# A change to a kernel

A Trainium2 kernel in Tile. Each change is traced through the code before it is run; then its result is given, and at the end why.

## The inputs

From the reference program:

~~~python
kernel_name = 'mk_xattn_seq_d4_seqx_r4_7b808c'
~~~

The reference program's inputs, by name, type and shape:

~~~text
x: float32 [8, 256, 512]
ctx_2048: float32 [8, 256, 512]
mask_1x1xSxS2_fc1: float32 [1, 1, 256, 256]
mask_Bx1xSxS2_ff1: float32 [8, 1, 256, 256]
L0_xattn_Wqkv0: float32 [3072, 256]
L0_xattn_Wqkv1: float32 [3072, 256]
L0_xattn_Winj0: float32 [3072, 256]
L0_xattn_Winj1: float32 [3072, 256]
L0_xattn_Wo: float32 [256, 1024]
L0_xattn_bo: float32 [256]
L0_xattn_r_w_bias: float32 [16, 64]
L1_xattn_ln1_w: float32 [512]
L1_xattn_ln1_b: float32 [512]
L1_xattn_ln2_w: float32 [512]
L1_xattn_ln2_b: float32 [512]
L1_xattn_maa_x: float32 [512]
L1_xattn_maa_w: float32 [512]
L1_xattn_maa_k: float32 [512]
L1_xattn_maa_v: float32 [512]
L1_xattn_maa_r: float32 [512]
L1_xattn_maa_g: float32 [512]
L1_xattn_maa_w1: float32 [512, 160]
L1_xattn_maa_w2: float32 [5, 32, 512]
L1_xattn_time_decay: float32 [512]
L1_xattn_decay_w1: float32 [512, 64]
L1_xattn_decay_w2: float32 [64, 512]
L1_xattn_faaaa: float32 [32, 16, 1]
L1_xattn_Wr: float32 [512, 512]
L1_xattn_Wk: float32 [512, 512]
L1_xattn_Wv: float32 [512, 512]
L1_xattn_Wg: float32 [512, 512]
L1_xattn_Wo: float32 [512, 512]
L1_xattn_gn_w: float32 [512]
L1_xattn_gn_b: float32 [512]
L1_xattn_fmaa_k: float32 [512]
L1_xattn_fmaa_r: float32 [512]
L1_xattn_fWk: float32 [512, 512]
L1_xattn_fWr: float32 [512, 512]
L1_xattn_fWv: float32 [512, 512]
L2_xattn_ln1_s: float32 [512]
L2_xattn_ln1_b: float32 [512]
L2_xattn_w_qkv: float32 [512, 1536]
L2_xattn_b_qkv: float32 [1536]
L2_xattn_w_ao: float32 [512, 512]
L2_xattn_b_ao: float32 [512]
L2_xattn_ln2_s: float32 [512]
L2_xattn_ln2_b: float32 [512]
L2_xattn_w_q: float32 [512, 512]
L2_xattn_b_q: float32 [512]
L2_xattn_w_kv: float32 [512, 1024]
L2_xattn_b_kv: float32 [1024]
L2_xattn_w_co: float32 [512, 512]
L2_xattn_b_co: float32 [512]
L2_xattn_ln3_s: float32 [512]
L2_xattn_ln3_b: float32 [512]
L2_xattn_w1: float32 [512, 2048]
L2_xattn_b1: float32 [2048]
L2_xattn_w2: float32 [2048, 512]
L2_xattn_b2: float32 [512]
L3_xattn_theta_w: float32 [128, 256]
L3_xattn_theta_b: float32 [128]
L3_xattn_phi_w: float32 [128, 256]
L3_xattn_phi_b: float32 [128]
L3_xattn_g_w: float32 [128, 256]
L3_xattn_g_b: float32 [128]
L3_xattn_w_w: float32 [256, 128]
L3_xattn_w_b: float32 [256]
L3_xattn_bn_gamma: float32 [256]
L3_xattn_bn_beta: float32 [256]
L3_xattn_bn_mean: float32 [256]
L3_xattn_bn_var: float32 [256]
~~~

## The kernel

This version passes the check below. Parts that the changes do not touch are left out, as marked.

~~~python
from contextlib import ExitStack
import numpy as np
import concourse.bass as bass
import concourse.tile as tile
from concourse import mybir
from concourse._compat import with_exitstack
from concourse.masks import make_identity
F32 = mybir.dt.float32
AF = mybir.ActivationFunctionType
ALU = mybir.AluOpType
AX = mybir.AxisListType
PSUM = bass.MemoryType.PSUM
P = 128
B, S, D = 8, 256, 512
ST = S // P
CT = D // P
EPS = 1e-5
PVEC = [
    ("bo", 2), ("rwb", 8),
    ("ln1_w", 4), ("ln1_b", 4), ("ln2_w", 4), ("ln2_b", 4),
    ("maa_x", 4), ("maa_w", 4), ("maa_k", 4), ("maa_v", 4), ("maa_r", 4), ("maa_g", 4),
    ("time_decay", 4), ("faaaa", 4), ("gn_w", 4), ("gn_b", 4), ("fmaa_k", 4), ("fmaa_r", 4),
# ... lines 23 to 26 left out
NPV = sum(n for _, n in PVEC)
# ... lines 28 to 31 left out
RVEC = [("a_bv", 512), ("a_bo", 512), ("c_bv", 512), ("c_bo", 512), ("b2", 512), ("pg_b", 256)]
NRV = sum(n for _, n in RVEC)
# ... lines 34 to 39 left out
def layernorm_T(g, wk, pool, ps_mm, xb, w_col, b_col, dst, off):
    nc = g.nc
    stats = pool.tile([P, ST, 6], F32, tag="ln_stats", name="ln_stats")
    mv = pool.tile([P, ST, 2], F32, tag="ln_mv", name="ln_mv")
    rstd = pool.tile([P, ST], F32, tag="ln_rstd", name="ln_rstd")
    for st in range(ST):
        nc.vector.bn_stats(stats[:, st, :], xb[:, st, :])
        nc.vector.bn_aggr(mv[:, st, :], stats[:, st, :])
    nc.scalar.activation(rstd, mv[:, :, 1], AF.Sqrt, bias=g.eps)
    nc.vector.reciprocal(rstd, rstd)
    xn = wk.tile([P, ST, D], F32, tag="xn", name="xn", bufs=3)
    for st in range(ST):
        nc.vector.tensor_scalar(
            xn[:, st, :], xb[:, st, :], mv[:, st, 0:1], rstd[:, st : st + 1],
            ALU.subtract, ALU.mult,
        )
    for c2 in range(CT // 2):
        tp = ps_mm.tile([P, 2, S], F32, tag="mm", name="ln_tp", bufs=3)
        for j in range(2):
            ct = 2 * c2 + j
            for st in range(ST):
                nc.tensor.transpose(
                    tp[:, j, st * P : (st + 1) * P], xn[:, st, ct * P : (ct + 1) * P], g.ident
                )
        for j in range(2):
            ct = 2 * c2 + j
            nc.scalar.activation(
                dst[:, ct, off : off + S], tp[:, j, :], AF.Identity,
                bias=g.pv(b_col, ct), scale=g.pv(w_col, ct),
            )
class Filler:
    def __init__(self):
        self.at = {}
    def put(self, slot, fn):
        self.at.setdefault(slot, []).append(fn)
    def run(self, slot):
        for fn in self.at.pop(slot, ()):
            fn()
def stage_l0(g, pools):
    nc, X, I = g.nc, g.X, g.I
    DH, NP, L = 64, 8, D
    wp, wk, sm, ps = pools("l0w", 1), pools("l0", 2), pools("l0s", 4), g.psum("l0p")
    Wqk = {}
    Wv = [wp.tile([P, 4, ST, 512], F32, name=f"wv{h}") for h in range(2)]
    WoT = wp.tile([P, NP, S], F32, name="WoT")
    us = {}
    def load_u(b):
        nc.sync.dma_start(out=X[:, b], in_=I["x"][b].rearrange("(k p) l -> p k l", p=P))
        us[b] = wk.tile([P, ST, L], F32, tag="u", name="u", bufs=2)
        nc.sync.dma_start(out=us[b], in_=I["ctx"][b].rearrange("(k p) l -> p k l", p=P))
    def load_w(b, pr):
        Wqk[b, pr] = wk.tile([P, 4, 2, ST, P], F32, tag="wqk", name="wqk", bufs=4)
        nc.sync.dma_start(out=Wqk[b, pr], in_=I["wqk"][pr])
# ... lines 93 to 100 left out
    ones = wp.tile([P, P], F32, name="ones")
    nc.vector.memset(ones, 1.0 / S)
    qs, ks, vs, avs, sms, pts = {}, {}, {}, {}, {}, {}
    n_ev = 0
    def evac(dst, src):
        nonlocal n_ev
        if n_ev % 2:
            nc.scalar.copy(dst, src)
        else:
            nc.vector.tensor_copy(dst, src)
        n_ev += 1
    def qk(b, pr, t):
        zb, u = X[:, b], us[b]
        pp = ps.tile([P, L], F32, tag="mm", name="qkp", bufs=3)
# ... lines 115 to 122 left out
        if t == 0:
            q = qs[b, pr] = wk.tile([P, L], F32, tag="q", name="q", bufs=2)
            nc.vector.tensor_scalar(q, pp, g.pv("rwb", pr), 1.0 / DH ** 0.5, ALU.add, ALU.mult)
        else:
            k_ = ks[b, pr] = wk.tile([P, L], F32, tag="k", name="k", bufs=2)
            nc.scalar.copy(k_, pp)
    def v(b, half, lt):
        if lt == 0:
            vs[b, half] = wk.tile([P, 4, 512], F32, tag="vT", name="vT", bufs=2)
        zb, u = X[:, b], us[b]
        m0 = 2 * (lt // 2)
        vp = ps.tile([P, 512], F32, tag="mm", name="vp", bufs=3)
        for i, src in enumerate((zb, u)):
# ... lines 136 to 141 left out
    def scores(b, pr, hf):
        out = []
        for j in range(2):
            it = 2 * hf + j
            ic = slice(it * P, (it + 1) * P)
            sp = ps.tile([P, 2, L], F32, tag="s", name="sp", bufs=2)
# ... lines 148 to 152 left out
            nmax = sm.tile([P, 2], F32, tag="nmax", name="nmax")
            nc.vector.tensor_reduce(nmax, sp, AX.X, ALU.max, negate=True)
            pe = wk.tile([P, 2, L], F32, tag="pe", name="pe", bufs=4)
            ssum = sm.tile([P, 2], F32, tag="ssum", name="ssum")
# ... lines 157 to 161 left out
            rinv = sm.tile([P, 2], F32, tag="rinv", name="rinv")
# ... lines 163 to 169 left out
    def transposes(b, pr, hf):
        pes = sms.pop((b, pr, hf))
        out = []
        for h in range(2):
            pt = wk.tile([P, 4, 2, P], F32, tag="pt", name="pt", bufs=3)
            for j2 in range(2):
                tp = ps.tile([P, 2, 2, P], F32, tag="mm", name="tp", bufs=3)
# ... lines 177 to 185 left out
    def values(b, pr, hf):
        pt = pts.pop((b, pr, hf))
        if hf == 0:
            avs[b, pr, 0] = ps.tile([P, L], F32, tag="av", name="av", bufs=1)
        av = avs[b, pr, 0]
# ... lines 191 to 199 left out
        if hf == 1:
            a = avs[b, pr] = wk.tile([P, L], F32, tag="av_sb", name="av_sb", bufs=8)
            nc.vector.tensor_copy(a, av)
    def out_proj(b, mt):
        zb = X[:, b]
        op = ps.tile([P, L], F32, tag="mm", name="op", bufs=3)
        for p in range(NP):
            nc.tensor.matmul(
                op, lhsT=WoT[:, p, mt * P : (mt + 1) * P], rhs=avs[b, p],
                start=(p == 0), stop=(p == NP - 1),
            )
        nc.vector.scalar_tensor_tensor(
            zb[:, mt, :], op, g.pv("bo", mt), zb[:, mt, :], ALU.add, ALU.add
        )
    sqs = {}
    def norm_mean(b):
        zb = X[:, b]
        mp = ps.tile([P, L], F32, tag="mm", name="mp", bufs=3)
        for k in range(ST):
            nc.tensor.matmul(mp, lhsT=ones, rhs=zb[:, k, :], start=(k == 0), stop=(k == ST - 1))
        sqs[b] = wk.tile([P, ST, L], F32, tag="sq", name="sq", bufs=1)
        for k in range(ST):
            nc.vector.tensor_tensor(zb[:, k, :], zb[:, k, :], mp, ALU.subtract)
            nc.gpsimd.tensor_tensor(sqs[b][:, k, :], zb[:, k, :], zb[:, k, :], ALU.mult)
    def norm_var(b):
        zb = X[:, b]
        vp = ps.tile([P, L], F32, tag="mm", name="vp", bufs=3)
        for k in range(ST):
            nc.tensor.matmul(vp, lhsT=ones, rhs=sqs[b][:, k, :], start=(k == 0), stop=(k == ST - 1))
        rs = wk.tile([P, L], F32, tag="rs", name="rs", bufs=1)
        nc.scalar.activation(rs, vp, AF.Sqrt, bias=g.eps)
        nc.vector.reciprocal(rs, rs)
        for k in range(ST):
            nc.gpsimd.tensor_tensor(zb[:, k, :], zb[:, k, :], rs, ALU.mult)
    def slot(b, pr, hf):
        return (b * NP + pr) * 2 + hf
    fill = Filler()
    for b in range(B):
# ... lines 238 to 252 left out
        fill.put(slot(b + 1, 3, 0), lambda b=b: norm_var(b))
    every = [(b, pr, hf) for b in range(B) for pr in range(NP) for hf in range(2)]
    qk(0, 0, 0)
    qk(0, 0, 1)
# ... lines 257 to 261 left out
    for n, at in enumerate(every):
# ... lines 263 to 271 left out
def proj_T(g, ps, w, src, emit):
    for c2 in range(CT // 2):
        pp = ps.tile([P, 2, S], F32, tag="mm", name="proj", bufs=3)
        for j in range(2):
            o = (2 * c2 + j) * P
            for k in range(CT):
                g.nc.tensor.matmul(
                    pp[:, j, :], lhsT=w[:, k, o : o + P], rhs=src[:, k, :],
                    start=(k == 0), stop=(k == CT - 1),
                )
        emit(c2, pp)
def proj_S(g, ps, w, src, st):
    pp = ps.tile([P, D], F32, tag="mm", name="projs", bufs=3)
    for k in range(CT):
        g.nc.tensor.matmul(
            pp, lhsT=src[:, k, st * P : (st + 1) * P], rhs=w[:, k, :],
            start=(k == 0), stop=(k == CT - 1),
        )
    return pp
def shift_diff(g, pool, xs):
    sx = pool.tile([P, CT, S], F32, tag="sx", name="sx", bufs=1)
    g.nc.vector.tensor_tensor(sx, xs[:, :, 0:S], xs[:, :, 1 : S + 1], ALU.subtract)
    return sx
def stage_timemix(g, pools):
    nc, X, I = g.nc, g.X, g.I
    HS = 16
    cp, wk, sm, ps = pools("tmc", 1), pools("tm", 2), pools("tms", 2), g.psum("tmp")
    Wr, Wk, Wv, Wg, Wo = (g.w[n] for n in ("Wr", "Wk", "Wv", "Wg", "Wo"))
    def const(name, shape, src):
        t = cp.tile(shape, F32, name=name)
        nc.scalar.dma_start(out=t, in_=src)
        return t
    w1 = const("maa_w1", [P, CT, 160], I["maa_w1"].rearrange("(k p) f -> p k f", p=P))
    w2 = const("maa_w2", [P, 4, D], I["maa_w2p"])
    w2g = const("maa_w2g", [32, D], I["maa_w2g"])
    d1 = const("decay_w1", [P, CT, 64], I["decay_w1"].rearrange("(k p) f -> p k f", p=P))
    d2 = const("decay_w2", [64, D], I["decay_w2"])
    s0 = const("s0", [P, B, CT, HS], I["s0"])
    bones = const("bones", [P, P], I["bones"])
    gsel = const("gsel", [P, P + HS - 1], I["gsel"])
    bmean = cp.tile([P, P], F32, name="bmean")
    nc.vector.tensor_scalar(bmean, bones, 1.0 / HS, None, ALU.mult)
    bfa = cp.tile([P, CT, P], F32, name="bfa")
    for ct in range(CT):
        nc.vector.tensor_scalar(bfa[:, ct, :], bones, g.pv("faaaa", ct), None, ALU.mult)
    esel = cp.tile([P, HS, 8, HS], F32, name="esel")
    idv = g.ident.rearrange("p (h t) -> p h t", t=HS)
    for t in range(HS):
        nc.gpsimd.tensor_copy(esel[:, t], idv[:, :, t : t + 1].to_broadcast([P, 8, HS]))
    for b in range(B):
        xb = X[:, b]
        xs = wk.tile([P, CT, S + 1], F32, tag="xs", name="xs")
        nc.gpsimd.tensor_copy(xs[:, :, 0:1], g.sh[:, 1, :, b : b + 1])
        layernorm_T(g, wk, sm, ps, xb, "ln1_w", "ln1_b", xs, 1)
        xa = xs[:, :, 1 : S + 1]
        sx = shift_diff(g, wk, xs)
        xf = wk.tile([P, CT, S], F32, tag="xn", bufs=3, name="xxx")
        for ct in range(CT):
            nc.vector.scalar_tensor_tensor(
                xf[:, ct, :], sx[:, ct, :], g.pv("maa_x", ct), xa[:, ct, :], ALU.mult, ALU.add
            )
        tp = ps.tile([P, 2, S], F32, tag="mm", name="tp", bufs=3)
        for j, (lo, m) in enumerate(((0, P), (P, 32))):
            for k in range(CT):
                nc.tensor.matmul(
                    tp[:m, j, :], lhsT=w1[:, k, lo : lo + m], rhs=xf[:, k, :],
                    start=(k == 0), stop=(k == CT - 1),
                )
        t4 = wk.tile([P, S], F32, tag="t4", name="t4")
        nc.scalar.activation(t4, tp[:, 0, :], AF.Tanh)
        tg = wk.tile([32, S], F32, tag="tg", name="tg", bufs=1)
        nc.scalar.activation(tg, tp[:32, 1, :], AF.Tanh)
        def mixed(f, maa):
            y = wk.tile([P, CT, S], F32, tag="xn", bufs=3, name=f"x_{maa}")
            for c2 in range(CT // 2):
                mp = ps.tile([P, 2, S], F32, tag="mm", name="mp", bufs=3)
                for j in range(2):
                    ct = 2 * c2 + j
                    c = slice(ct * P, (ct + 1) * P)
                    if f < 4:
                        nc.tensor.matmul(mp[:, j, :], lhsT=w2[:, f, c], rhs=t4, start=True, stop=True)
                    else:
                        nc.tensor.matmul(mp[:, j, :], lhsT=w2g[:, c], rhs=tg, start=True, stop=True)
                for j in range(2):
                    ct = 2 * c2 + j
                    nc.vector.scalar_tensor_tensor(
                        y[:, ct, :], mp[:, j, :], g.pv(maa, ct), sx[:, ct, :], ALU.add, ALU.mult
                    )
            nc.gpsimd.tensor_tensor(y, y, xa, ALU.add)
            return y
        def new(tag, bufs=2):
            return wk.tile([P, CT, S], F32, tag=tag, name=tag, bufs=bufs)
        xw = mixed(0, "maa_w")
        dp = ps.tile([64, S], F32, tag="mm", name="dp", bufs=3)
        for k in range(CT):
            nc.tensor.matmul(dp, lhsT=d1[:, k, :], rhs=xw[:, k, :], start=(k == 0), stop=(k == CT - 1))
        dt = wk.tile([64, S], F32, tag="dt", name="dt", bufs=1)
        nc.scalar.activation(dt, dp, AF.Tanh)
        w = new("w")
        for c2 in range(CT // 2):
            wp = ps.tile([P, 2, S], F32, tag="mm", name="wp", bufs=3)
            for j in range(2):
                ct = 2 * c2 + j
                nc.tensor.matmul(
                    wp[:, j, :], lhsT=d2[:, ct * P : (ct + 1) * P], rhs=dt, start=True, stop=True
                )
            for j in range(2):
                ct = 2 * c2 + j
                nc.scalar.activation(w[:, ct, :], wp[:, j, :], AF.Exp, bias=g.pv("time_decay", ct))
        nc.scalar.activation(w, w, AF.Exp, scale=-1.0)
        k_, v_, r_, g_ = new("k"), new("v"), new("r"), new("g", 1)
        def copy_to(dst):
            def emit(c2, pp):
                nc.scalar.copy(dst[:, 2 * c2 : 2 * c2 + 2, :], pp)
            return emit
        proj_T(g, ps, Wk, mixed(1, "maa_k"), copy_to(k_))
        proj_T(g, ps, Wv, mixed(2, "maa_v"), copy_to(v_))
        proj_T(g, ps, Wr, mixed(3, "maa_r"), copy_to(r_))
        def silu2(c2, pp):
            d = g_[:, 2 * c2 : 2 * c2 + 2, :]
            nc.scalar.activation(d, pp, AF.Tanh, scale=0.5)
            nc.vector.scalar_tensor_tensor(d, d, 1.0, pp, ALU.add, ALU.mult)
        proj_T(g, ps, Wg, mixed(4, "maa_g"), silu2)
        rk = wk.tile([P, CT, S], F32, tag="xn", bufs=3, name="rk")
        nc.gpsimd.tensor_tensor(rk, r_, k_, ALU.mult)
        y = wk.tile([P, CT, S], F32, tag="y", name="y", bufs=1)
        for c2 in range(CT // 2):
            hp = ps.tile([P, 2, S], F32, tag="mm", name="hp", bufs=3)
            for j in range(2):
                ct = 2 * c2 + j
                nc.tensor.matmul(hp[:, j, :], lhsT=bfa[:, ct, :], rhs=rk[:, ct, :], start=True, stop=True)
            c = slice(2 * c2, 2 * c2 + 2)
            nc.vector.tensor_tensor(y[:, c, :], hp, v_[:, c, :], ALU.mult)
        for ct in range(CT):
            yp = ps.tile([P, S], F32, tag="y", name="yp")
            for t2 in range(HS // 2):
                vb = ps.tile([P, 2, S], F32, tag="vb", name="vb", bufs=3)
                for j in range(2):
                    nc.tensor.matmul(
                        vb[:, j, :], lhsT=esel[:, 2 * t2 + j].rearrange("p h s -> p (h s)"),
                        rhs=v_[:, ct, :], start=True, stop=True,
                    )
                a = wk.tile([P, 2, S], F32, tag="a", name="a")
                nc.vector.tensor_tensor(
                    a, vb, k_[:, ct : ct + 1, :].to_broadcast([P, 2, S]), ALU.mult
                )
                s = wk.tile([P, 2, S], F32, tag="s", name="s")
                nc.gpsimd.tensor_copy(
                    s[:, :, 0:1], s0[:, b, ct, 2 * t2 : 2 * t2 + 2].unsqueeze(2)
                )
                for j in range(2):
                    t = 2 * t2 + j
                    nc.vector.tensor_tensor_scan(
                        s[:, j, 1:S], w[:, ct, 0 : S - 1], a[:, j, 0 : S - 1],
                        s0[:, b, ct, t : t + 1], ALU.mult, ALU.add,
                    )
                rs = wk.tile([P, 2, S], F32, tag="rs", name="rs")
                (nc.vector if t2 % 2 else nc.gpsimd).tensor_tensor(
                    rs, s, r_[:, ct : ct + 1, :].to_broadcast([P, 2, S]), ALU.mult
                )
                for j in range(2):
                    t = 2 * t2 + j
                    nc.tensor.matmul(
                        yp, lhsT=gsel[:, HS - 1 - t : HS - 1 - t + P], rhs=rs[:, j, :],
                        start=(t == 0), stop=(t == HS - 1),
                    )
            nc.vector.tensor_tensor(y[:, ct, :], y[:, ct, :], yp, ALU.add)
        std = wk.tile([P, CT, S], F32, tag="xn", bufs=3, name="std")
        for c2 in range(CT // 2):
            c = slice(2 * c2, 2 * c2 + 2)
            mp = ps.tile([P, 2, S], F32, tag="mm", name="gmean", bufs=3)
            nc.tensor.matmul(mp, lhsT=bmean, rhs=y[:, c, :], start=True, stop=True)
            nc.vector.tensor_tensor(y[:, c, :], y[:, c, :], mp, ALU.subtract)
            sq = wk.tile([P, 2, S], F32, tag="a", name="sq")
            nc.scalar.activation(sq, y[:, c, :], AF.Square)
            vp = ps.tile([P, 2, S], F32, tag="mm", name="gvar", bufs=3)
            nc.tensor.matmul(vp, lhsT=bmean, rhs=sq, start=True, stop=True)
            nc.scalar.activation(std[:, c, :], vp, AF.Sqrt, bias=g.eps)
        nc.vector.reciprocal(std, std)
        nc.gpsimd.tensor_tensor(y, y, std, ALU.mult)
        for ct in range(CT):
            nc.vector.tensor_scalar(
                y[:, ct, :], y[:, ct, :], g.pv("gn_w", ct), g.pv("gn_b", ct), ALU.mult, ALU.add
            )
        nc.vector.scalar_tensor_tensor(g_, g_, 0.5, y, ALU.mult, ALU.mult)
        for st in range(ST):
            op = proj_S(g, ps, Wo, g_, st)
            nc.vector.tensor_tensor(xb[:, st, :], xb[:, st, :], op, ALU.add)
def stage_channelmix(g, wk, sm, ps):
    nc, X = g.nc, g.X
    fWk, fWr, fWv = (g.w[n] for n in ("fWk", "fWr", "fWv"))
    for b in range(B):
        xb = X[:, b]
        xs = wk.tile([P, CT, S + 1], F32, tag="xs", name="xs")
        nc.gpsimd.tensor_copy(xs[:, :, 0:1], g.sh[:, 0, :, b : b + 1])
        layernorm_T(g, wk, sm, ps, xb, "ln2_w", "ln2_b", xs, 1)
        sx = shift_diff(g, wk, xs)
        mix = []
        for nm, tag in (("fmaa_k", "q"), ("fmaa_r", "v")):
            y = wk.tile([P, CT, S], F32, tag=tag, name=nm)
            for ct in range(CT):
                nc.vector.scalar_tensor_tensor(
                    y[:, ct, :], sx[:, ct, :], g.pv(nm, ct), xs[:, ct, 1 : S + 1], ALU.mult, ALU.add
                )
            mix.append(y)
        kk = wk.tile([P, CT, S], F32, tag="enc", name="kk")
        def relu2(c2, pp):
            d = kk[:, 2 * c2 : 2 * c2 + 2, :]
            nc.scalar.activation(d, pp, AF.Relu)
            nc.gpsimd.tensor_tensor(d, d, d, ALU.mult)
        proj_T(g, ps, fWk, mix[0], relu2)
        for st in range(ST):
            rp = proj_S(g, ps, fWr, mix[1], st)
            th = wk.tile([P, D], F32, tag="pe", name="th", bufs=3)
            nc.scalar.activation(th, rp, AF.Tanh, scale=0.5)
            vp = proj_S(g, ps, fWv, kk, st)
            nc.vector.scalar_tensor_tensor(th, th, 1.0, vp, ALU.add, ALU.mult)
            nc.vector.scalar_tensor_tensor(
                xb[:, st, :], th, 0.5, xb[:, st, :], ALU.mult, ALU.add
            )
def stage_attention(g, wk, sm, ps, cross):
    nc, X, I = g.nc, g.X, g.I
    HD = 32
    pre = "c_" if cross else "a_"
    Wq, Wk, Wv, Wo = (g.w[pre + n] for n in ("wq", "wk", "wv", "wo"))
    n = 0
    for b in range(B):
        xb = X[:, b]
        ln = wk.tile([P, CT, S], F32, tag="xs", name="ln")
        layernorm_T(g, wk, sm, ps, xb, pre + "ln_s", pre + "ln_b", ln, 0)
        for st in range(ST):
            nc.gpsimd.tensor_tensor(xb[:, st, :], xb[:, st, :], g.rv(pre + "bo"), ALU.add)
        if cross:
            src = wk.tile([P, CT, S], F32, tag="enc", name="enc")
            nc.sync.dma_start(out=src, in_=I["ctxT"][b].rearrange("(k p) s -> p k s", p=P))
            mk = wk.tile([P, 1, ST, S], F32, tag="mk", name="mk")
            nc.sync.dma_start(out=mk[:, 0], in_=I["mask_b"][b].rearrange("(t p) k -> p t k", p=P))
            mb = wk.tile([P, 1, ST, S], F32, tag="mb", name="mb")
            nc.gpsimd.tensor_scalar(mb, mk, 10000.0, -10000.0, ALU.mult, ALU.add)
        else:
            src, mk, mb = ln, g.mk, g.mb
        q = wk.tile([P, CT, S], F32, tag="q", name="q")
        def emit_q(c2, pp):
            for j in range(2):
                ct = 2 * c2 + j
                nc.vector.tensor_scalar(
                    q[:, ct, :], pp[:, j, :], g.pv(pre + "bq", ct), 1.0 / HD ** 0.5,
                    ALU.add, ALU.mult,
                )
        proj_T(g, ps, Wq, ln, emit_q)
        v = wk.tile([P, ST, D], F32, tag="v", name="v")
        for st in range(ST):
            vp = proj_S(g, ps, Wv, src, st)
            nc.vector.tensor_tensor(v[:, st, :], vp, g.rv(pre + "bv"), ALU.add)
        cx = wk.tile([P, CT, S], F32, tag="cx", name="cx")
        def heads(c2, pp):
            nonlocal n
            for j in range(2):
# ... lines 530 to 537 left out
                cp = ps.tile([P, S], F32, tag="av", name="cp", bufs=1)
                for qt in range(ST):
# ... lines 540 to 542 left out
                    for hp in range(2):
                        sp = ps.tile([P, 2, S], F32, tag="s", name="sp")
# ... lines 545 to 548 left out
                        pe = wk.tile([P, 2, S], F32, tag="pe", name="pe", bufs=3)
                        nc.vector.tensor_tensor(pe, sp, m2, ALU.mult)
                        nc.gpsimd.tensor_tensor(pe, pe, b2, ALU.add)
                        nmax = sm.tile([P, 2], F32, tag="nmax", name="nmax")
                        nc.vector.tensor_reduce(nmax, pe, AX.X, ALU.max, negate=True)
                        ssum = sm.tile([P, 2], F32, tag="ssum", name="ssum")
# ... lines 555 to 559 left out
                        rinv = sm.tile([P, 2], F32, tag="rinv", name="rinv")
# ... lines 561 to 564 left out
                        tp = ps.tile([P, 2, ST, P], F32, tag="t", name="tp")
# ... lines 566 to 570 left out
                        pt = wk.tile([P, 2, ST, P], F32, tag="pt", name="pt", bufs=3)
# ... lines 572 to 585 left out
def stage_mlp(g, wk, sm, ps):
    nc, X = g.nc, g.X
    for b in range(B):
        xb = X[:, b]
        ln = wk.tile([P, CT, S], F32, tag="xs", name="ln")
# ... lines 591 to 593 left out
        ops = [ps.tile([P, D], F32, tag="s", name=f"mo{st}") for st in range(ST)]
        for f4 in range(4):
            w1, w2 = g.w[f"w1_{f4}"], g.w[f"w2_{f4}"]
            def emit(c2, pp):
                h = wk.tile([P, 2, S], F32, tag="pe", name="h", bufs=3)
                for j in range(2):
                    nc.scalar.activation(
                        h[:, j, :], pp[:, j, :], AF.Gelu_apprx_tanh,
                        bias=g.pv("b1", 4 * f4 + 2 * c2 + j),
                    )
                for st in range(ST):
                    for j in range(2):
                        f = 4 * f4 + 2 * c2 + j
                        nc.tensor.matmul(
                            ops[st], lhsT=h[:, j, st * P : (st + 1) * P], rhs=w2[:, 2 * c2 + j, :],
                            start=(f == 0), stop=(f == 15),
                        )
# ... lines 611 to 613 left out
def stage_l3(g, cp, wk, sm, ps, out):
    nc, X, I = g.nc, g.X, g.I
    thw, pgw, www = g.thw, g.pgw, g.www
    sc = cp.tile([P, ST], F32, name="bn_sc")
    nc.scalar.activation(sc, g.pv2("bn_var"), AF.Sqrt, bias=g.eps)
    nc.vector.reciprocal(sc, sc)
    nc.vector.tensor_tensor(sc, sc, g.pv2("bn_gamma"), ALU.mult)
    sh = cp.tile([P, ST], F32, name="bn_sh")
    nc.vector.tensor_tensor(sh, g.pv2("w_b"), g.pv2("bn_mean"), ALU.subtract)
    nc.vector.tensor_tensor(sh, sh, sc, ALU.mult)
    nc.vector.tensor_tensor(sh, sh, g.pv2("bn_beta"), ALU.add)
    for b in range(B):
        xb = X[:, b]
        u = wk.tile([P, ST, D], F32, tag="enc", name="u")
        nc.sync.dma_start(out=u, in_=I["ctx"][b].rearrange("(k p) l -> p k l", p=P))
        pg = wk.tile([P, 4, S], F32, tag="q", name="pg")
        for m2 in range(2):
            pp = ps.tile([P, 2, S], F32, tag="mm", name="pgp", bufs=3)
            for j in range(2):
                m = (2 * m2 + j) * P
                for k in range(ST):
                    nc.tensor.matmul(
                        pp[:, j, :], lhsT=u[:, k, m : m + P], rhs=pgw[:, k, :],
                        start=(k == 0), stop=(k == ST - 1),
                    )
            nc.vector.tensor_tensor(
                pg[:, 2 * m2 : 2 * m2 + 2, :], pp,
                g.rv("pg_b").unsqueeze(1).to_broadcast([P, 2, S]), ALU.add,
            )
        mp = ps.tile([P, P], F32, tag="mm", name="mp", bufs=3)
        for m in range(4):
            nc.tensor.matmul(
                mp, lhsT=pg[:, m, 0:P], rhs=pg[:, m, P : 2 * P], start=(m == 0), stop=(m == 3)
            )
        mm = wk.tile([P, P], F32, tag="mb", name="mm")
        nc.scalar.mul(mm, mp, 1.0 / D)
        tp = ps.tile([P, D], F32, tag="mm", name="thp", bufs=3)
        for k in range(ST):
            nc.tensor.matmul(tp, lhsT=thw[:, k, :], rhs=xb[:, k, :], start=(k == 0), stop=(k == ST - 1))
        th = wk.tile([P, D], F32, tag="pe", name="th", bufs=3)
        nc.scalar.activation(th, tp, AF.Identity, bias=g.pv("theta_b", 0))
        yp = ps.tile([P, D], F32, tag="mm", name="yp", bufs=3)
        nc.tensor.matmul(yp, lhsT=mm, rhs=th, start=True, stop=True)
        y = wk.tile([P, D], F32, tag="pt", name="y", bufs=3)
        nc.scalar.copy(y, yp)
        o = wk.tile([P, ST, D], F32, tag="v", name="o")
        for t in range(ST):
            wp = ps.tile([P, D], F32, tag="mm", name="wyp", bufs=3)
            nc.tensor.matmul(wp, lhsT=www[:, t * P : (t + 1) * P], rhs=y, start=True, stop=True)
            nc.scalar.activation(
                o[:, t, :], wp, AF.Identity, bias=sh[:, t : t + 1], scale=sc[:, t : t + 1]
            )
            nc.gpsimd.tensor_tensor(o[:, t, :], o[:, t, :], xb[:, t, :], ALU.add)
        nc.scalar.dma_start(out=out[b].rearrange("(t p) c -> p t c", p=P), in_=o)
@with_exitstack
def fused_layers(ctx: ExitStack, tc: tile.TileContext, I, out):
    nc = tc.nc
    g = Ctx()
    g.nc, g.I = nc, I
    gp = ctx.enter_context(tc.tile_pool(name="glob", bufs=1))
    X = g.X = gp.tile([P, B, ST, D], F32, name="X")
    pvec = gp.tile([P, NPV], F32, name="pvec")
    nc.scalar.dma_start(out=pvec, in_=I["pvec"])
    g.pv = lambda name, i: pvec[:, PCOL[name] + i : PCOL[name] + i + 1]
    g.pv2 = lambda name: pvec[:, PCOL[name] : PCOL[name] + 2]
    g.ident = gp.tile([P, P], F32, name="ident")
    make_identity(nc, g.ident)
    g.eps = gp.tile([P, 1], F32, name="eps")
    nc.vector.memset(g.eps, EPS)
    g.sh = gp.tile([P, 2, CT, B], F32, name="sh")
    nc.scalar.dma_start(out=g.sh, in_=I["sh"])
    stack = ExitStack()
    def pools(name, bufs):
        return stack.enter_context(tc.tile_pool(name=name, bufs=bufs))
    def psum(name):
        return stack.enter_context(tc.tile_pool(name=name, bufs=2, space=PSUM))
    g.psum = psum
    with stack, tc.manual_schedule(engines={mybir.EngineType.PE}):
        stage_l0(g, pools)
    wpool = ctx.enter_context(tc.tile_pool(name="weights", bufs=8))
    g.w = {}
    def load(name, src, col=0):
        t = wpool.tile([P, CT, D], F32, tag="w", name=name)
        nc.sync.dma_start(
            out=t, in_=src.rearrange("(k p) o -> p k o", p=P)[:, :, col : col + D]
        )
        g.w[name] = t
    for nm in ("Wk", "Wv", "Wr", "Wg", "Wo", "fWk", "fWr", "fWv"):
        load(nm, I["l1" + nm + "T"])
    with stack:
        stage_timemix(g, pools)
    cp = ctx.enter_context(tc.tile_pool(name="late", bufs=1))
    wk = ctx.enter_context(tc.tile_pool(name="wk", bufs=2))
    sm = ctx.enter_context(tc.tile_pool(name="sm", bufs=2))
    ps = ctx.enter_context(tc.tile_pool(name="ps", bufs=2, space=PSUM))
    rvec = cp.tile([P, NRV], F32, name="rvec")
    nc.scalar.dma_start(out=rvec, in_=I["rvec"].partition_broadcast(P))
    g.rv = lambda name: rvec[:, RCOL[name] : RCOL[name] + dict(RVEC)[name]]
    g.mk = cp.tile([P, 1, ST, S], F32, name="mask_f")
    nc.scalar.dma_start(out=g.mk[:, 0], in_=I["mask_f"].rearrange("(t p) k -> p t k", p=P))
    g.mb = cp.tile([P, 1, ST, S], F32, name="mask_fb")
    nc.gpsimd.tensor_scalar(g.mb, g.mk, 10000.0, -10000.0, ALU.mult, ALU.add)
    g.kpads = [cp.tile([P, 4, S], F32, name=f"kpad{i}") for i in range(2)]
    for kp in g.kpads:
        nc.vector.memset(kp, 0.0)
    g.thw = cp.tile([P, ST, P], F32, name="thw")
    nc.scalar.dma_start(out=g.thw, in_=I["thwT"].rearrange("(k p) o -> p k o", p=P))
    g.pgw = cp.tile([P, ST, S], F32, name="pgw")
    nc.scalar.dma_start(out=g.pgw, in_=I["pgwT"].rearrange("(k p) o -> p k o", p=P))
    g.www = cp.tile([P, S], F32, name="www")
    nc.scalar.dma_start(out=g.www, in_=I["wwT"])
    stage_channelmix(g, wk, sm, ps)
    load("a_wq", I["w_qkv"], 0)
    load("a_wk", I["w_qkv"], D)
    load("a_wv", I["w_qkv"], 2 * D)
    load("a_wo", I["w_ao"])
    load("c_wq", I["w_q"])
    load("c_wk", I["w_kv"], 0)
    load("c_wv", I["w_kv"], D)
    load("c_wo", I["w_co"])
    stage_attention(g, wk, sm, ps, cross=False)
    def load_mlp(f4):
        load(f"w1_{f4}", I["w1"], f4 * D)
        load(f"w2_{f4}", I["w2"][f4 * D : (f4 + 1) * D, :])
    load_mlp(0)
    load_mlp(1)
    stage_attention(g, wk, sm, ps, cross=True)
    load_mlp(2)
    load_mlp(3)
    stage_mlp(g, wk, sm, ps)
    stage_l3(g, cp, wk, sm, ps, out)
def host_layout(i):
    f = np.float32
    L0 = {k[9:]: np.asarray(v) for k, v in i.items() if k.startswith("L0_xattn_")}
    L1 = {k[9:]: np.asarray(v) for k, v in i.items() if k.startswith("L1_xattn_")}
    L2 = {k[9:]: np.asarray(v) for k, v in i.items() if k.startswith("L2_xattn_")}
    L3 = {k[9:]: np.asarray(v) for k, v in i.items() if k.startswith("L3_xattn_")}
    x, c = np.asarray(i["x"]), np.asarray(i["ctx_2048"])
    T = lambda a: np.ascontiguousarray(np.asarray(a).T)
    a = {
        "x": x, "ctx": c, "ctxT": np.ascontiguousarray(c.transpose(0, 2, 1)),
        "mask_f": np.asarray(i["mask_1x1xSxS2_fc1"]).reshape(S, S),
        "mask_b": np.asarray(i["mask_Bx1xSxS2_ff1"]).reshape(B, S, S),
        "WoT": T(L0["Wo"]),
    }
    w = np.stack([L0[n].reshape(3, 1024, ST, P) for n in ("Wqkv0", "Winj0", "Wqkv1", "Winj1")])
    a["wqk"] = w[:, :2].reshape(4, 2, 8, P, ST, P).transpose(2, 5, 0, 1, 4, 3)
    a["wv"] = w[:, 2].reshape(4, 2, 512, ST, P).transpose(1, 4, 0, 3, 2)
    for nm in ("Wr", "Wk", "Wv", "Wg", "Wo", "fWk", "fWr", "fWv"):
        a["l1" + nm + "T"] = T(L1[nm])
    for nm in ("maa_w1", "decay_w1", "decay_w2"):
        a[nm] = L1[nm]
    w2 = L1["maa_w2"]
    w2p = np.zeros((P, 4, D), w2.dtype)
    for j in range(4):
        w2p[32 * j : 32 * j + 32, j] = w2[j]
    a["maa_w2p"], a["maa_w2g"] = w2p, np.ascontiguousarray(w2[4])
    a["sh"] = np.ascontiguousarray(c[:, 0:2].reshape(B, 2, CT, P).transpose(3, 1, 2, 0))
    a["s0"] = np.ascontiguousarray(c[:, 2:18].reshape(B, CT, P, 16).transpose(2, 0, 1, 3))
    head = np.arange(P) // 16
    same = (head[:, None] == head[None, :]).astype(f)
    a["bones"] = same
    gs = np.zeros((P, P + 15), f)
    gs[np.arange(P), 16 * head + 15] = 1.0
    a["gsel"] = gs
    for nm in ("w_qkv", "w_ao", "w_q", "w_kv", "w_co", "w1", "w2"):
        a[nm] = L2[nm]
    a["thwT"] = T(L3["theta_w"])
    a["pgwT"] = T(np.concatenate([L3["phi_w"], L3["g_w"]], 0))
    a["wwT"] = T(L3["w_w"])
    pv = {
        "bo": L0["bo"], "rwb": L0["r_w_bias"], "faaaa": L1["faaaa"],
        "a_ln_s": L2["ln1_s"], "a_ln_b": L2["ln1_b"], "c_ln_s": L2["ln2_s"], "c_ln_b": L2["ln2_b"],
        "m_ln_s": L2["ln3_s"], "m_ln_b": L2["ln3_b"],
        "a_bq": L2["b_qkv"][0:D], "a_bk": L2["b_qkv"][D : 2 * D],
        "c_bq": L2["b_q"], "c_bk": L2["b_kv"][0:D], "b1": L2["b1"],
    }
    for nm, _ in PVEC:
        if nm not in pv:
            pv[nm] = L1[nm] if nm in L1 else L3[nm]
    a["pvec"] = np.ascontiguousarray(
        np.concatenate([pv[nm].reshape(n, P).T for nm, n in PVEC], axis=1)
    )
    rv = {
        "a_bv": L2["b_qkv"][2 * D :], "a_bo": L2["b_ao"], "c_bv": L2["b_kv"][D:], "c_bo": L2["b_co"],
        "b2": L2["b2"], "pg_b": np.concatenate([L3["phi_b"], L3["g_b"]]),
    }
    a["rvec"] = np.concatenate([rv[nm].reshape(-1) for nm, _ in RVEC])
    return {k: np.ascontiguousarray(v) for k, v in a.items()}
def kernel(**inputs):
    import concourse.bacc as _bacc
# ... lines 805 to 808 left out
    for name, a in host.items():
        arrays[f"in_{name}_dram"] = a
        aps[name] = nc.dram_tensor(
            f"in_{name}_dram", a.shape, mybir.dt.from_np(a.dtype), kind="ExternalInput"
        ).ap()
    out = nc.dram_tensor("out_0_dram", (B, S, D), F32, kind="ExternalOutput").ap()
    with tile.TileContext(nc) as tc:
        fused_layers(tc, aps, out)
    r = _run(nc, [arrays], core_ids=[0])
    return r.results[0]["out_0_dram"]
~~~

## The check

Each version is built for the chip and then run in the instruction-level simulator with its race detector on. The run must end, and the outputs must be finite and agree with the reference within bounds. A version can fail by a data race, a semaphore race, a deadlock, NaN or inf, wrong values, a read of memory that it has not written, or a refusal by the build. The simulator fills memory that was never written with NaN and refuses most reads of bytes that still belong to an earlier tile. Tile gives a tile its slot at its first write; tiles of one tag take their slots in the order in which the code first writes them, while other ready work may be reordered; a deadlock over slots is found when the kernel is built. The race detector takes semaphore waits and drains, with what follows from them, as order. Queue order serves between TensorE's matmuls and transposes, except in the row-tile case below; on another engine it does not order a compute instruction's write after an earlier compute instruction's read, whatever the distance. It also counts as data races, when nothing orders them, two engines on one PSUM bank and 32-partition quadrant, reads included; two matmuls from different row tiles of one tiling mode into one bank and quadrant; and two Pool instructions in which different Q7 cores both read or both write the same 16 partitions, the cores being counted from each operand's start partition. A wait on an engine's compute instruction covers its earlier compute instructions. Most reads of SBUF or PSUM bytes last written under another tensor's name are refused, padding included.

## Change 1, to the kernel above

~~~diff
--- before.py
+++ after.py
@@ -294,7 +294,7 @@
     return sx
 def stage_timemix(g, pools):
     nc, X, I = g.nc, g.X, g.I
-    HS = 16
+    HS, NG = 16, 4
     cp, wk, sm, ps = pools("tmc", 1), pools("tm", 2), pools("tms", 2), g.psum("tmp")
     Wr, Wk, Wv, Wg, Wo = (g.w[n] for n in ("Wr", "Wk", "Wv", "Wg", "Wo"))
     def const(name, shape, src):
@@ -306,23 +306,22 @@
     w2g = const("maa_w2g", [32, D], I["maa_w2g"])
     d1 = const("decay_w1", [P, CT, 64], I["decay_w1"].rearrange("(k p) f -> p k f", p=P))
     d2 = const("decay_w2", [64, D], I["decay_w2"])
-    s0 = const("s0", [P, B, CT, HS], I["s0"])
+    s0 = const("s0", [P, B, CT, 2, 2 * NG], I["s0"])
     bones = const("bones", [P, P], I["bones"])
-    gsel = const("gsel", [P, P + HS - 1], I["gsel"])
-    bmean = cp.tile([P, P], F32, name="bmean")
-    nc.vector.tensor_scalar(bmean, bones, 1.0 / HS, None, ALU.mult)
+    bmean = const("bmean", [P, P], I["bmean"])
+    esel = const("esel", [P, 4, P], I["esel"])
+    gsel = const("gsel", [P, 4, 32], I["gsel"])
     bfa = cp.tile([P, CT, P], F32, name="bfa")
     for ct in range(CT):
         nc.vector.tensor_scalar(bfa[:, ct, :], bones, g.pv("faaaa", ct), None, ALU.mult)
-    esel = cp.tile([P, HS, 8, HS], F32, name="esel")
-    idv = g.ident.rearrange("p (h t) -> p h t", t=HS)
-    for t in range(HS):
-        nc.gpsimd.tensor_copy(esel[:, t], idv[:, :, t : t + 1].to_broadcast([P, 8, HS]))
-    for b in range(B):
+    def new(tag, bufs=2):
+        return wk.tile([P, CT, S], F32, tag=tag, name=tag, bufs=bufs)
+    def front(b):
         xb = X[:, b]
-        xs = wk.tile([P, CT, S + 1], F32, tag="xs", name="xs")
-        nc.gpsimd.tensor_copy(xs[:, :, 0:1], g.sh[:, 1, :, b : b + 1])
+        xs = wk.tile([P, CT, S + 1], F32, tag="xs", name="xs", bufs=1)
+        nc.scalar.copy(xs[:, :, 0:1], g.sh[:, 1, :, b : b + 1])
         layernorm_T(g, wk, sm, ps, xb, "ln1_w", "ln1_b", xs, 1)
+        yield
         xa = xs[:, :, 1 : S + 1]
         sx = shift_diff(g, wk, xs)
         xf = wk.tile([P, CT, S], F32, tag="xn", bufs=3, name="xxx")
@@ -337,10 +336,11 @@
                     tp[:m, j, :], lhsT=w1[:, k, lo : lo + m], rhs=xf[:, k, :],
                     start=(k == 0), stop=(k == CT - 1),
                 )
-        t4 = wk.tile([P, S], F32, tag="t4", name="t4")
+        t4 = wk.tile([P, S], F32, tag="t4", name="t4", bufs=1)
         nc.scalar.activation(t4, tp[:, 0, :], AF.Tanh)
         tg = wk.tile([32, S], F32, tag="tg", name="tg", bufs=1)
         nc.scalar.activation(tg, tp[:32, 1, :], AF.Tanh)
+        yield
         def mixed(f, maa):
             y = wk.tile([P, CT, S], F32, tag="xn", bufs=3, name=f"x_{maa}")
             for c2 in range(CT // 2):
@@ -359,8 +359,6 @@
                     )
             nc.gpsimd.tensor_tensor(y, y, xa, ALU.add)
             return y
-        def new(tag, bufs=2):
-            return wk.tile([P, CT, S], F32, tag=tag, name=tag, bufs=bufs)
         xw = mixed(0, "maa_w")
         dp = ps.tile([64, S], F32, tag="mm", name="dp", bufs=3)
         for k in range(CT):
@@ -378,20 +376,68 @@
             for j in range(2):
                 ct = 2 * c2 + j
                 nc.scalar.activation(w[:, ct, :], wp[:, j, :], AF.Exp, bias=g.pv("time_decay", ct))
-        nc.scalar.activation(w, w, AF.Exp, scale=-1.0)
-        k_, v_, r_, g_ = new("k"), new("v"), new("r"), new("g", 1)
+        yield
+        k_, v_, r_, g_ = new("k"), new("v"), new("r"), new("g")
         def copy_to(dst):
             def emit(c2, pp):
                 nc.scalar.copy(dst[:, 2 * c2 : 2 * c2 + 2, :], pp)
             return emit
         proj_T(g, ps, Wk, mixed(1, "maa_k"), copy_to(k_))
+        yield
         proj_T(g, ps, Wv, mixed(2, "maa_v"), copy_to(v_))
+        yield
         proj_T(g, ps, Wr, mixed(3, "maa_r"), copy_to(r_))
+        yield
         def silu2(c2, pp):
             d = g_[:, 2 * c2 : 2 * c2 + 2, :]
             nc.scalar.activation(d, pp, AF.Tanh, scale=0.5)
             nc.vector.scalar_tensor_tensor(d, d, 1.0, pp, ALU.add, ALU.mult)
         proj_T(g, ps, Wg, mixed(4, "maa_g"), silu2)
+        yield w, k_, v_, r_, g_
+    def recur(b, ct, w, k_, v_, r_, y):
+        w4 = wk.tile([P, 4, S], F32, tag="w4", name="w4")
+        nc.scalar.memzero(w4[:, :, 0:1])
+        nc.scalar.activation(
+            w4[:, :, 1:S], w[:, ct : ct + 1, 0 : S - 1].to_broadcast([P, 4, S - 1]), AF.Exp, scale=-1.0
+        )
+        yp = ps.tile([P, S], F32, tag="y", name="yp", bufs=1)
+        for hf in range(2):
+            a = wk.tile([P, NG, 2, S], F32, tag="a", name="a")
+            nc.scalar.copy(
+                a[:, :, :, 0], s0[:, b, ct, hf].rearrange("p (n j) -> p n j", j=2)
+            )
+            vbs = [ps.tile([P, 2, S], F32, tag="vb", name="vb", bufs=4) for _ in range(NG)]
+            for j in range(2):
+                for n in range(NG):
+                    r = slice(32 * n, 32 * n + 32)
+                    nc.tensor.matmul(
+                        vbs[n][:, j, :], lhsT=esel[r, 2 * hf + j, :], rhs=v_[r, ct, :],
+                        start=True, stop=True,
+                    )
+            for n in range(NG):
+                nc.vector.tensor_tensor(
+                    a[:, n, :, 1:S], vbs[n][:, :, 0 : S - 1],
+                    k_[:, ct : ct + 1, 0 : S - 1].to_broadcast([P, 2, S - 1]), ALU.mult,
+                )
+            rs = wk.tile([P, NG, 2, S], F32, tag="rs", name="rs")
+            for n2 in range(2):
+                av = a[:, 2 * n2 : 2 * n2 + 2].rearrange("p n j l -> p (n j l)")
+                nc.vector.tensor_tensor_scan(
+                    av, w4.rearrange("p j l -> p (j l)"), av, 0.0, ALU.mult, ALU.add
+                )
+                nc.gpsimd.tensor_tensor(
+                    rs[:, 2 * n2 : 2 * n2 + 2].rearrange("p n j l -> p (n j) l"),
+                    a[:, 2 * n2 : 2 * n2 + 2].rearrange("p n j l -> p (n j) l"),
+                    r_[:, ct : ct + 1, :].to_broadcast([P, 4, S]), ALU.mult,
+                )
+            for j in range(2):
+                for n in range(NG):
+                    nc.tensor.matmul(
+                        yp[32 * n : 32 * n + 32, :], lhsT=gsel[:, 2 * hf + j, :], rhs=rs[:, n, j, :],
+                        start=(hf == 0 and j == 0), stop=(hf == 1 and j == 1),
+                    )
+        nc.vector.tensor_tensor(y[:, ct, :], y[:, ct, :], yp, ALU.add)
+    def start_y(k_, v_, r_):
         rk = wk.tile([P, CT, S], F32, tag="xn", bufs=3, name="rk")
         nc.gpsimd.tensor_tensor(rk, r_, k_, ALU.mult)
         y = wk.tile([P, CT, S], F32, tag="y", name="y", bufs=1)
@@ -402,47 +448,16 @@
                 nc.tensor.matmul(hp[:, j, :], lhsT=bfa[:, ct, :], rhs=rk[:, ct, :], start=True, stop=True)
             c = slice(2 * c2, 2 * c2 + 2)
             nc.vector.tensor_tensor(y[:, c, :], hp, v_[:, c, :], ALU.mult)
-        for ct in range(CT):
-            yp = ps.tile([P, S], F32, tag="y", name="yp")
-            for t2 in range(HS // 2):
-                vb = ps.tile([P, 2, S], F32, tag="vb", name="vb", bufs=3)
-                for j in range(2):
-                    nc.tensor.matmul(
-                        vb[:, j, :], lhsT=esel[:, 2 * t2 + j].rearrange("p h s -> p (h s)"),
-                        rhs=v_[:, ct, :], start=True, stop=True,
-                    )
-                a = wk.tile([P, 2, S], F32, tag="a", name="a")
-                nc.vector.tensor_tensor(
-                    a, vb, k_[:, ct : ct + 1, :].to_broadcast([P, 2, S]), ALU.mult
-                )
-                s = wk.tile([P, 2, S], F32, tag="s", name="s")
-                nc.gpsimd.tensor_copy(
-                    s[:, :, 0:1], s0[:, b, ct, 2 * t2 : 2 * t2 + 2].unsqueeze(2)
-                )
-                for j in range(2):
-                    t = 2 * t2 + j
-                    nc.vector.tensor_tensor_scan(
-                        s[:, j, 1:S], w[:, ct, 0 : S - 1], a[:, j, 0 : S - 1],
-                        s0[:, b, ct, t : t + 1], ALU.mult, ALU.add,
-                    )
-                rs = wk.tile([P, 2, S], F32, tag="rs", name="rs")
-                (nc.vector if t2 % 2 else nc.gpsimd).tensor_tensor(
-                    rs, s, r_[:, ct : ct + 1, :].to_broadcast([P, 2, S]), ALU.mult
-                )
-                for j in range(2):
-                    t = 2 * t2 + j
-                    nc.tensor.matmul(
-                        yp, lhsT=gsel[:, HS - 1 - t : HS - 1 - t + P], rhs=rs[:, j, :],
-                        start=(t == 0), stop=(t == HS - 1),
-                    )
-            nc.vector.tensor_tensor(y[:, ct, :], y[:, ct, :], yp, ALU.add)
+        return y
+    def back(b, y, g_):
+        xb = X[:, b]
         std = wk.tile([P, CT, S], F32, tag="xn", bufs=3, name="std")
         for c2 in range(CT // 2):
             c = slice(2 * c2, 2 * c2 + 2)
             mp = ps.tile([P, 2, S], F32, tag="mm", name="gmean", bufs=3)
             nc.tensor.matmul(mp, lhsT=bmean, rhs=y[:, c, :], start=True, stop=True)
             nc.vector.tensor_tensor(y[:, c, :], y[:, c, :], mp, ALU.subtract)
-            sq = wk.tile([P, 2, S], F32, tag="a", name="sq")
+            sq = wk.tile([P, 2, S], F32, tag="sq", name="sq")
             nc.scalar.activation(sq, y[:, c, :], AF.Square)
             vp = ps.tile([P, 2, S], F32, tag="mm", name="gvar", bufs=3)
             nc.tensor.matmul(vp, lhsT=bmean, rhs=sq, start=True, stop=True)
@@ -450,13 +465,25 @@
         nc.vector.reciprocal(std, std)
         nc.gpsimd.tensor_tensor(y, y, std, ALU.mult)
         for ct in range(CT):
-            nc.vector.tensor_scalar(
-                y[:, ct, :], y[:, ct, :], g.pv("gn_w", ct), g.pv("gn_b", ct), ALU.mult, ALU.add
+            nc.scalar.activation(
+                y[:, ct, :], y[:, ct, :], AF.Identity, bias=g.pv("gn_b", ct), scale=g.pv("gn_w", ct)
             )
         nc.vector.scalar_tensor_tensor(g_, g_, 0.5, y, ALU.mult, ALU.mult)
         for st in range(ST):
             op = proj_S(g, ps, Wo, g_, st)
             nc.vector.tensor_tensor(xb[:, st, :], xb[:, st, :], op, ALU.add)
+    ahead = front(0)
+    for got in ahead:
+        pass
+    for b in range(B):
+        w, k_, v_, r_, g_ = got
+        ahead = front(b + 1) if b + 1 < B else iter(())
+        y = start_y(k_, v_, r_)
+        for ct in range(CT):
+            recur(b, ct, w, k_, v_, r_, y)
+            for _ in range(2):
+                got = next(ahead, got)
+        back(b, y, g_)
 def stage_channelmix(g, wk, sm, ps):
     nc, X = g.nc, g.X
     fWk, fWr, fWv = (g.w[n] for n in ("fWk", "fWr", "fWv"))
@@ -690,18 +717,21 @@
     g.psum = psum
     with stack, tc.manual_schedule(engines={mybir.EngineType.PE}):
         stage_l0(g, pools)
-    wpool = ctx.enter_context(tc.tile_pool(name="weights", bufs=8))
+    wpool = ctx.enter_context(tc.tile_pool(name="weights", bufs=5))
     g.w = {}
-    def load(name, src, col=0):
-        t = wpool.tile([P, CT, D], F32, tag="w", name=name)
+    def load(name, src, col=0, pool=None):
+        t = (pool or wpool).tile([P, CT, D], F32, tag="w", name=name)
         nc.sync.dma_start(
             out=t, in_=src.rearrange("(k p) o -> p k o", p=P)[:, :, col : col + D]
         )
         g.w[name] = t
-    for nm in ("Wk", "Wv", "Wr", "Wg", "Wo", "fWk", "fWr", "fWv"):
+    for nm in ("Wk", "Wv", "Wr", "Wg", "Wo"):
         load(nm, I["l1" + nm + "T"])
     with stack:
         stage_timemix(g, pools)
+    wpool2 = ctx.enter_context(tc.tile_pool(name="weights2", bufs=3))
+    for nm in ("fWk", "fWr", "fWv"):
+        load(nm, I["l1" + nm + "T"])
     cp = ctx.enter_context(tc.tile_pool(name="late", bufs=1))
     wk = ctx.enter_context(tc.tile_pool(name="wk", bufs=2))
     sm = ctx.enter_context(tc.tile_pool(name="sm", bufs=2))
@@ -723,9 +753,9 @@
     g.www = cp.tile([P, S], F32, name="www")
     nc.scalar.dma_start(out=g.www, in_=I["wwT"])
     stage_channelmix(g, wk, sm, ps)
-    load("a_wq", I["w_qkv"], 0)
-    load("a_wk", I["w_qkv"], D)
-    load("a_wv", I["w_qkv"], 2 * D)
+    load("a_wq", I["w_qkv"], 0, wpool2)
+    load("a_wk", I["w_qkv"], D, wpool2)
+    load("a_wv", I["w_qkv"], 2 * D, wpool2)
     load("a_wo", I["w_ao"])
     load("c_wq", I["w_q"])
     load("c_wk", I["w_kv"], 0)
@@ -761,6 +791,10 @@
     a["wv"] = w[:, 2].reshape(4, 2, 512, ST, P).transpose(1, 4, 0, 3, 2)
     for nm in ("Wr", "Wk", "Wv", "Wg", "Wo", "fWk", "fWr", "fWv"):
         a["l1" + nm + "T"] = T(L1[nm])
+    vo = np.arange(D).reshape(CT, 8, 16).transpose(0, 2, 1).reshape(-1)
+    for nm in ("Wv", "Wg"):
+        a["l1" + nm + "T"] = a["l1" + nm + "T"][:, vo]
+    a["l1WoT"] = a["l1WoT"][vo]
     for nm in ("maa_w1", "decay_w1", "decay_w2"):
         a[nm] = L1[nm]
     w2 = L1["maa_w2"]
@@ -769,19 +803,21 @@
         w2p[32 * j : 32 * j + 32, j] = w2[j]
     a["maa_w2p"], a["maa_w2g"] = w2p, np.ascontiguousarray(w2[4])
     a["sh"] = np.ascontiguousarray(c[:, 0:2].reshape(B, 2, CT, P).transpose(3, 1, 2, 0))
-    a["s0"] = np.ascontiguousarray(c[:, 2:18].reshape(B, CT, P, 16).transpose(2, 0, 1, 3))
-    head = np.arange(P) // 16
-    same = (head[:, None] == head[None, :]).astype(f)
-    a["bones"] = same
-    gs = np.zeros((P, P + 15), f)
-    gs[np.arange(P), 16 * head + 15] = 1.0
-    a["gsel"] = gs
+    s0 = c[:, 2:18].reshape(B, CT, P, 4, 2, 2).transpose(2, 0, 1, 4, 3, 5)
+    a["s0"] = s0.reshape(P, B, CT, 2, 8)
+    hs, th = np.arange(P) // 16, np.arange(P) % 8
+    a["bones"] = (hs[:, None] == th[None, :]).astype(f)
+    a["bmean"] = (th[:, None] == th[None, :]).astype(f) / 16
+    t4 = np.arange(P) // 8 % 4
+    a["esel"] = np.stack([((t4 == t)[:, None] & (th[:, None] == hs[None, :])) for t in range(4)], 1).astype(f)
+    a["gsel"] = np.stack([((t4 == t)[None, :32] & (hs[:, None] == th[None, :32])) for t in range(4)], 1).astype(f)
     for nm in ("w_qkv", "w_ao", "w_q", "w_kv", "w_co", "w1", "w2"):
         a[nm] = L2[nm]
     a["thwT"] = T(L3["theta_w"])
     a["pgwT"] = T(np.concatenate([L3["phi_w"], L3["g_w"]], 0))
     a["wwT"] = T(L3["w_w"])
     pv = {
+        "gn_w": L1["gn_w"][vo], "gn_b": L1["gn_b"][vo],
         "bo": L0["bo"], "rwb": L0["r_w_bias"], "faaaa": L1["faaaa"],
         "a_ln_s": L2["ln1_s"], "a_ln_b": L2["ln1_b"], "c_ln_s": L2["ln2_s"], "c_ln_b": L2["ln2_b"],
         "m_ln_s": L2["ln3_s"], "m_ln_b": L2["ln3_b"],
~~~

### Trace

**Step 1, inventory.**
- `stage_timemix` header: adds `NG = 4`.
- Constants: `s0` becomes [P,8,4,2,8]; `bmean`, `esel` [P,4,P] and `gsel` [P,4,32] come from DRAM.
- `front(b)` is a generator; `xs` and `t4` go to one buffer, `g` to two; the in-place second Exp on `w` goes.
- `recur`: tags `w4`, `a`, `rs`; PSUM `vb` bufs=4, `yp` bufs=1; row-tiled and column-tiled matmuls.
- `start_y`, `back`: tag `sq`, group-norm affine on ScalarE.
- Driver loop: interleaves `front(b + 1)` with `recur(b, ...)`.
- `fused_layers`: `weights` falls from 8 to 5 buffers; new `weights2` with 3; `load` takes `pool`; `a_wq`, `a_wk`, `a_wv` go to `weights2`.
- Host: permutation `vo` on Wv, Wg, Wo, gn_w, gn_b; new selectors.

**Step 2, permutation and selectors.** `vo` puts value channel (head h, t) at partition 8t+h. Row group n holds t = 4n..4n+3. `esel[p, q, m]` is 1 where p//8%4 == q and p%8 == m//16, so with q = 2hf+j, `vbs[n]` gets value t = 4n+2hf+j of head m//16. `s0` is transposed to (hf, n, j), the same t. `gsel[p, q, c]` sends the sum over head p//16 to column c with c//8 == q and c%8 equal to the head, giving partition 32n+8q+h = 8t+h. `bones` (k head equals m%8) and `bmean` (equal m%8, /16) suit this order. Wo rows use `vo`. Values agree.

**Step 3, scan.** Does the joined scan leak across segments? `w4[:, :, 0:1]` is zero, so at each of the four starts in 1024 elements the state becomes `a[..., 0]`, the initial state. At l the factor is exp(-w[l-1]) and the addend k[l-1]·v[l-1], as before. Columns 0 and 1:S together cover `a` and `w4` completely, so no unwritten byte is read. This closes.

**Step 4, PSUM.** Tags `mm` 3, `y` 1, `vb` 4 make 8 banks of 2 KiB. Do different row tiles meet in one bank? Each n has its own `vb` tile, which fills one bank. Both j matmuls in it use row tile n, and the next owner waits for the VectorE read that followed them. `yp` is written at partitions 32n with K=128, so the four outputs are column tiles in different quadrants. The Trainium skill's PSUM page says that `first_mm` clears the bank only on the quadrants written. `start=(hf == 0 and j == 0)` therefore starts each quadrant once without erasing another's sum. No conflict here.

**Step 5, generator.** `front` yields seven times: after layernorm, t4/tg, w, k, v, r, then the tuple. The driver calls `next(ahead, got)` 4×2 = 8 times. Call 7 returns the tuple, and call 8 finds the end and returns the default, that same tuple. For b=7 the empty iterator keeps `got`. At b=0 `for got in ahead` leaves the last yield. Tags `w k v r g` hold two generations, and b+2 starts only after `back(b)` in the code. `xs` and `sx` end with `mixed(4)`, before the next front. The `xn` tiles are consumed inside their section. No slot cycle arises in this stage.

**Step 6, space in the time-mix stage, in bytes per partition.** glob: 32768 + pvec about 576 + 512 + 32 + 256 = 34144 (part of PVEC is left out; its width is counted from the names in use). weights 5×8192 = 40960. tmc: 2560+8192+2048+1024+2048+2048+512+512+2048+512+2048 = 23552. tm: xs 4128, sx 4096, xn 12288, t4/tg/dt 3072, w/k/v/r/g 40960, y 4096, w4 8192, a 16384, rs 16384, sq 4096 = 113696. tms: 256. The total is 212608 against about 212,800. It fits by about 200 bytes, narrowly. Later stages hold 5+3 weight buffers, as many as before.

**Step 7, weight slots, first trips.** `weights` (5 slots): Wk, Wv, Wr, Wg, Wo; then fWk, fWr, fWv once time-mix has released slots; then `a_wo`, `c_wq`, `c_wk`, `c_wv`, `c_wo` as time-mix and channel-mix release theirs. `weights2` (3 slots): a_wq, a_wk, a_wv. Both pools are sound up to here.

**Step 8, weight slots, the MLP.** `load_mlp` is untouched and calls `load(f"w1_{f4}", I["w1"], f4 * D)` without a pool, so `(pool or wpool)` picks the five-slot pool. `load_mlp(0)` and `load_mlp(1)` stand before the cross attention. w1_0 can take a_wo's slot; w2_0, w1_1 and w2_1 must wait for cross-attention weights. Does that alone lock? The `enc` and `mk` DMAs have other tags and may be scheduled ahead of the blocked loads. Cross attention can then finish and free its slots. By itself this is only a delay.

**Step 9, the eight MLP weights.** First-write order in tag `w` is w1_0, w2_0, w1_1, w2_1, w1_2, w2_2, w1_3, w2_3. Five slots hold w1_0 to w1_2. The sixth, w2_2, needs one of those released. In `stage_mlp` the loop `for b in range(B)` is outside `for f4 in range(4)`, and `w1, w2 = g.w[f"w1_{f4}"], g.w[f"w2_{f4}"]` is taken in every batch. A release depends on all readers, so w2_0 is held until b=7 has read it. The `proj_T` call taking `w1` is among lines left out, but the only printed place that takes it is inside the batch loop.

Can b=7 run its f4=0 part before b=0 finishes? The `ops` tiles use tag `s`, two buffers, two per batch. The b=1 pair waits for the b=0 pair. The b=0 accumulation ends at `stop=(f == 15)`, whose rhs is w2_3. So w2_3 waits for slots, the slots wait for the last batch, and the last batch waits for b=0, which waits for w2_3. The old pool held all eight at once. The three slots of `weights2` are never offered to these loads.

**Step 10, remaining places.** The new ScalarE copies and the affine read SBUF written under the same names. GpSimd's `rs` product touches only SBUF. `yp` and the `vb` tiles are read by VectorE. Whether `nc.scalar.memzero` exists as a builder the Trainium skill does not say; nothing printed speaks against it.

**Step 11, forecast.** The new recurrence is expected to be sound. The certain fault is the slot cycle over tag `w` in `weights`: eight weights live across all batches in five slots, on every schedule. It should be found as a deadlock when the kernel is built. The lesser risk is the space margin of about 200 bytes, which would be a refusal.

Verdict before the run: it deadlocks (chance of passing: 3 in 100).

### Result

The version deadlocked.

~~~text
DeadlockException: Deadlock detected!
Tile u_24777 (needed by I-24778, InstDMACopy from kernel.py::655) is waiting for a slot of tag 'enc' of pool 'wk' (bufs=2); all of that tag's slots are held by u_24695, u_24736.
Tile xn_24053 (needed by I-24054, InstTensorScalarPtr from kernel.py::52) is waiting for a slot of tag 'xn' (without tag= or offset=, a tile's tag is its name) of pool 'wk' (bufs=3); all of that tag's slots are held by xn_23570, xn_23731, xn_23892.
Tile ln_mv_24367 (needed by I-24370, InstBNStatsAggregate from kernel.py::47) is waiting for a slot of tag 'ln_mv' (without tag= or offset=, a tile's tag is its name) of pool 'sm' (bufs=2); all of that tag's slots are held by ln_mv_24045, ln_mv_24206.
Tile w2_2_23393 (needed by I-23394, InstDMACopy from kernel.py::724) is waiting for a slot of tag 'w' of pool 'weights' (bufs=5); all of that tag's slots are held by w1_0_19303, w1_1_19307, w1_2_23391, w2_0_19305, w2_1_19309.
If the tiles on a line above must be live at the same time, raise bufs= for their tag or give some of them another tag.
  line 851, in kernel: with tile.TileContext(nc) as tc:
~~~

## Trying a fix

Steps 8 and 9 found it: `w2_2_23393` waits in tag 'w' of pool 'weights' (bufs=5), held by w1_0, w2_0, w1_1, w2_1 and w1_2. Moving three of `load_mlp`'s eight loads to `wpool2` supplies the missing slots without enlarging either pool.

~~~diff
--- before.py
+++ after.py
@@ -764,6 +764,6 @@
     stage_attention(g, wk, sm, ps, cross=False)
     def load_mlp(f4):
-        load(f"w1_{f4}", I["w1"], f4 * D)
-        load(f"w2_{f4}", I["w2"][f4 * D : (f4 + 1) * D, :])
+        load(f"w1_{f4}", I["w1"], f4 * D, wpool2 if f4 < 2 else None)
+        load(f"w2_{f4}", I["w2"][f4 * D : (f4 + 1) * D, :], 0, wpool2 if f4 == 0 else None)
     load_mlp(0)
     load_mlp(1)
~~~

w1_0, w2_0 and w1_1 take the three slots that a_wq, a_wk and a_wv leave; w2_1 takes a_wo's, and the last four follow the cross-attention weights. All eight can then stay live. No bytes are added. What the deadlock may have hidden is a fault in the new time-mix recurrence, such as a race or wrong values; the recount of selectors and banks finds none, so a pass is likely. Chance of passing: 87 in 100.

The patched version passed the check.

The run confirms that the eight loads fit when three go to `wpool2`; the patched version was not run on a chip. The patch cures the fault and gives up no printed part of the change: neither pool grows and no line of the recurrence is touched. The pass covers both edited lines together, so the choice of these three tiles is not proven to be the only one that works.

## Why change 1 failed

The rule that decides the case is the builder's: a tile's slot is freed only after all its readers, and a sixth live tile has no place in a tag of five slots. Before the change, `bufs=8` in one pool gave the same loads and the same batch loop a slot each. The waits on `xn`, `ln_mv` and `enc` are likely consequences: layernorms of later batches and `stage_l3` loads that got ahead and filled their tags.

On a chip. The build stops while the instructions are being ordered, so no program exists and nothing reaches a chip.

The trace in hindsight. Steps 8 and 9 decided it and hold. Step 8 rightly took the waits for cross-attention weights as a delay only, since five MLP tiles did obtain slots. Recounts agree: seven yields against eight `next` calls, 23552 and 113696 bytes, 212608 in all, about 200 spare.

Step 9 said openly that the `proj_T` call is left out. The printed `w2` reader alone would not close the cycle, because the four `w2` tiles fit in five slots; the `w1` tiles must be held as well, and the message bears this out by listing three of them among the holders.

The narrow margin of step 6 stands unchanged in the patched version, which builds, as does `nc.scalar.memzero` from step 10. The run also bears out the forecast that the new recurrence is sound, which the deadlock had left untested.

To carry over. When a change splits or shrinks a pool of weights, recount for every later stage how many tiles of the tag are live at once, including loads whose lines did not change. If the weights are loaded once, before the batch loop, and every batch reads them all, every weight stays live to the last batch.
